# A change to a kernel

A Trainium2 kernel in raw Bass. Each change is traced through the code before it is run; then its result is given, and at the end why.

## The inputs

From the reference program:

~~~python
kernel_name = 'mk_conv_seq_d2_conv_nchw512_0d2925'
_drawn_inputs = setup_inputs
def setup_inputs(seed: int = 0):
    np.random.seed(seed)
    _w = jnp.asarray
    def _rec_inputs():
        import jax
        import jax.numpy as jnp
        _gk = jax.random.key(seed)
        x = 7.22e-05 + 1 * jax.random.normal(jax.random.fold_in(_gk, 1), (4, 512, 64, 64), jnp.float32)
        return x
    x = _rec_inputs()
    def _L0_conv_setup():
        import jax, jax.numpy as jnp
        import numpy as np
        B, C, H, W = (4, 512, 64, 64)
        CI = C // 4
        key = jax.random.key(seed)
        ks = jax.random.split(key, 9)
        s = 1.0 / np.sqrt(C)
        si = 1.0 / np.sqrt(CI)
        return {'x': jax.random.normal(ks[0], (B, C, H, W), dtype=jnp.float32), 'wq': jax.random.uniform(ks[1], (CI, C), jnp.float32, -s, s), 'bq': jax.random.uniform(ks[2], (CI,), jnp.float32, -s, s), 'wk': jax.random.uniform(ks[3], (CI, C), jnp.float32, -s, s), 'bk': jax.random.uniform(ks[4], (CI,), jnp.float32, -s, s), 'wv': jax.random.uniform(ks[5], (CI, C), jnp.float32, -s, s), 'bv': jax.random.uniform(ks[6], (CI,), jnp.float32, -s, s), 'wo': jax.random.uniform(ks[7], (C, CI), jnp.float32, -si, si), 'bo': jax.random.uniform(ks[8], (C,), jnp.float32, -si, si)}
    _L0_conv_all = _L0_conv_setup()
    _L0_conv_in = {k: v for k, v in _L0_conv_all.items() if k in ('wq', 'bq', 'wk', 'bk', 'wv', 'bv', 'wo', 'bo', )}
    del _L0_conv_all
    def _L1_conv_setup():
        import jax, jax.numpy as jnp
        import numpy as np
        CB = 4
        CD = 128
        key = jax.random.key(seed)
        kx, kw = jax.random.split(key)
        x = jax.random.normal(kx, (8, 512, 128, 128), dtype=jnp.float32)
        wc = jax.random.normal(kw, (CB, CD, CD), dtype=jnp.float32) * 0.02
        return {'x': x, 'wc': wc}
    _L1_conv_all = _L1_conv_setup()
    _L1_conv_in = {k: v for k, v in _L1_conv_all.items() if k in ('wc', )}
    del _L1_conv_all
    return {
        "x": x,
        "L0_conv_wq": _L0_conv_in["wq"],
        "L0_conv_bq": _L0_conv_in["bq"],
        "L0_conv_wk": _L0_conv_in["wk"],
        "L0_conv_bk": _L0_conv_in["bk"],
        "L0_conv_wv": _L0_conv_in["wv"],
        "L0_conv_bv": _L0_conv_in["bv"],
        "L0_conv_wo": _L0_conv_in["wo"],
        "L0_conv_bo": _L0_conv_in["bo"],
        "L1_conv_wc": _L1_conv_in["wc"],
    }
def setup_inputs(seed=0):
    import zlib
    import numpy as np
    out = dict(_drawn_inputs(seed))
    spreads = {}
    factors = {'L0_conv_bq': 4.046, 'L0_conv_bk': 8.0, 'L0_conv_bv': 3.607}
    for name, (base, spread) in spreads.items():
        noise = np.random.default_rng([zlib.crc32(name.encode()), seed]).standard_normal(out[name].shape)
        drawn = base * np.exp(spread * noise) if base else spread * noise
        out[name] = jnp.asarray(drawn.astype(out[name].dtype))
    for name, factor in factors.items():
        out[name] = (out[name] * factor).astype(out[name].dtype)
    return out
~~~

## The kernel

This version passes the check below. Lines that stand in the diff are not repeated here, as marked.

~~~python
import concourse.bass as bass
from concourse import mybir
from contextlib import ExitStack
def attention_conv_kernel(nc: bass.Bass, x: bass.AP, wq: bass.AP, bq: bass.AP, wk: bass.AP,
                          bk: bass.AP, wv: bass.AP, bv: bass.AP, wo: bass.AP, bo: bass.AP,
                          wc: bass.AP, out: bass.AP):
    fp32 = mybir.dt.float32
    fp32r = mybir.dt.float32r
    ALU = mybir.AluOpType
    ACT = mybir.ActivationFunctionType
    AX = mybir.AxisListType
    B, C, H, W = x.shape
    N = H * W
    P = 128
    CT = C // P
    QC = 512
    CHUNKS = N // QC
# ... lines 18 to 24 stand in the diff
    with ctx:
        def sb(name, shape, dt=fp32):
# ... lines 27 to 88 stand in the diff
        s_ready = sem("s_ready")
        s_saved = sem("s_saved")
# ... lines 91 to 110 stand in the diff
        block = ctx.enter_context(nc.Block())
        @block.sync
        def _(sp):
# ... lines 114 to 170 stand in the diff
                if n:
                    pe.wait_ge(setup_saved, n)
                for c in range(CT):
# ... lines 174 to 241 stand in the diff
                    if ahead:
# ... lines 243 to 283 stand in the diff
                queries(g0 + 1)
# ... lines 285 to 346 stand in the diff
            pool.memset(ident[:, :], 0.0).then_inc(ident_zero, 1)
# ... lines 348 to 363 stand in the diff
                add = dve.tensor_tensor(M_sb[:, g, :], M_sb[:, g, :], ident[:, :], ALU.add)
# ... lines 365 to 391 stand in the diff
                                         in1=q_hi[:, :].bitcast(fp32), op0=ALU.add,
                                         op1=ALU.subtract).then_inc(q_lo_done, 1)
            def running_max(p, h, g):
                if h == 0:
                    dve.wait_ge(s_saved, PAIRS * g + p + 1)
                tile = s_sb[:, p, h, :]
                if p == 0 and h == 0:
                    dve.tensor_copy(max_ps[:, :], tile).then_inc(max_done, 1)
                    return
# ... lines 401 to 447 stand in the diff
                        running_max(p, h, g0)
# ... lines 449 to 457 stand in the diff
    import numpy as _np
    import concourse.bacc as _bacc
    from concourse import mybir as _mybir
    from concourse.bass_utils import run_bass_kernel_spmd as _run
    nc = _bacc.Bacc("TRN2", target_bir_lowering=False, num_devices=1)
    arrays, args = {}, []
    for name in _INS:
        a = _np.ascontiguousarray(inputs[name])
        arrays[f"in_{name}_dram"] = a
        args.append(nc.dram_tensor(f"in_{name}_dram", a.shape, _mybir.dt.from_np(a.dtype),
                                   kind="ExternalInput").ap())
    shape = tuple(inputs["x"].shape)
    out = nc.dram_tensor("out_dram", shape, _mybir.dt.float32, kind="ExternalOutput").ap()
    attention_conv_kernel(nc, *args, out)
    r = _run(nc, [arrays], core_ids=[0])
    return r.results[0]["out_dram"]
~~~

## The check

Each version is built for the chip and then run in the instruction-level simulator with its race detector on. The run must end, and the outputs must be finite and agree with the reference within bounds. A version can fail by a data race, a semaphore race, a deadlock, NaN or inf, wrong values, a read of memory that it has not written, or a refusal by the build. The simulator fills memory that was never written with NaN and refuses most reads of bytes that still belong to an earlier tile.

## Change 1, to the kernel above

~~~diff
--- before.py
+++ after.py
@@ -18,7 +18,8 @@
     PAIRS = N // P // 2
     PT = QC // P
     RING = 4
-    assert wq.shape[0] == P and wc.shape[1] == P and CHUNKS % 2 == 0
+    SPLIT_AT = PAIRS - 6
+    assert wq.shape[0] == P and wc.shape[1] == P and PAIRS == 2 * CHUNKS and PAIRS >= 8
     x_v = x.rearrange("b (c p) h w -> p b c (h w)", p=P)
     out_v = out.rearrange("b (c p) h w -> p b c (h w)", p=P)
     ctx = ExitStack()
@@ -27,62 +28,75 @@
             return ctx.enter_context(nc.sbuf_tensor(name, shape, dt))
         def sem(name):
             return ctx.enter_context(nc.semaphore(name))
-        w_nat = sb("w_nat", [P, 3, C])
-        wT = sb("wT", [P, 3, CT, P])
-        wo_sb = sb("wo_sb", [P, CT, P])
+        wT_hi = sb("wT_hi", [P, 3, CT, P], fp32r)
+        wT_lo = sb("wT_lo", [P, 3, CT, P], fp32r)
         M_sb = sb("M_sb", [P, CT, P])
         woM = sb("woM", [P, CT, P])
         bq_c = sb("bq_c", [P, 1])
         bk_c = sb("bk_c", [P, 1])
-        bv_row = sb("bv_row", [1, P])
-        bv_all = sb("bv_all", [P, P])
+        bv_c = sb("bv_c", [P, 1])
         bo_c = sb("bo_c", [P, CT])
-        boM = sb("boM", [P, CT])
+        y_bias = sb("y_bias", [P, CT])
         ident = sb("ident", [P, P])
         ones = sb("ones", [P, P])
-        x_a = sb("x_a", [P, CT, QC])
-        x_b = sb("x_b", [P, CT, QC])
+        s_sb = sb("s_sb", [P, PAIRS, 2, QC])
+        w_nat = s_sb[:, 0:2, :, :].rearrange("p a b n -> p (a b) n")
+        wo_nat = s_sb[:, 2, 0, :].rearrange("p (g c) -> p g c", g=CT)
+        x_raw = sb("x_raw", [P, CT, QC])
+        xs_hi = sb("xs_hi", [P, CT, QC], fp32r)
+        xs_lo = sb("xs_lo", [P, CT, QC], fp32r)
         k_hi = sb("k_hi", [P, N], fp32r)
         k_lo = sb("k_lo", [P, N], fp32r)
-        v_sb = sb("v_sb", [P, N // P, P])
+        v_nat = sb("v_nat", [P, PAIRS, P])
+        v_hi = sb("v_hi", [P, PAIRS, P], fp32r)
+        v_lo = sb("v_lo", [P, PAIRS, P], fp32r)
         q_hi = sb("q_hi", [P, QC], fp32r)
         q_lo = sb("q_lo", [P, QC], fp32r)
-        s_sb = sb("s_sb", [P, PAIRS, 2, QC])
-        p_sb = sb("p_sb", [P, RING, 2, QC])
+        p_nat = sb("p_nat", [P, RING, QC])
+        p_hi = sb("p_hi", [P, RING, QC], fp32r)
+        p_lo = sb("p_lo", [P, RING, QC], fp32r)
         max_sb = sb("max_sb", [P, QC])
         max_col = sb("max_col", [P, PT])
-        max_diag = sb("max_diag", [P, PT, P])
         max_all = sb("max_all", [P, QC])
         sum_sb = sb("sum_sb", [P, QC])
+        sum2_sb = sb("sum2_sb", [P, QC])
+        rsum_col = sb("rsum_col", [P, PT])
         rsum_all = sb("rsum_all", [P, QC])
+        diag = sb("diag", [P, PT, P])
         a_sb = sb("a_sb", [P, QC])
-        y_sb = sb("y_sb", [P, CT, QC])
         def bank(name, shape):
             return ctx.enter_context(nc.psum_tensor(name, shape, fp32))
         s_ps = bank("s_ps", [P, 2, 2, QC])
         pv_ps = bank("pv_ps", [P, QC])
-        maxb_ps = bank("maxb_ps", [P, QC])
+        p_ps = bank("p_ps", [P, QC])
         sum_ps = bank("sum_ps", [P, QC])
         max_ps = bank("max_ps", [P, QC])
         q_ps = s_ps[:, 0, 0, :]
         y_ps = [s_ps[:, 0, 1, :], s_ps[:, 1, 0, :], s_ps[:, 1, 1, :], s_ps[:, 0, 0, :]]
         max_t = max_ps[:, :].rearrange("p (k j) -> p k j", k=PT)
+        diag_row = diag[:, :, :].rearrange("p k j -> p (k j)")
         w_loaded = sem("w_loaded")
         consts_ready = sem("consts_ready")
         ident_zero = sem("ident_zero")
         m_ready = sem("m_ready")
         setup_ps = sem("setup_ps")
+        setup_hi = sem("setup_hi")
         setup_saved = sem("setup_saved")
-        xkv_a = sem("xkv_a")
-        xkv_b = sem("xkv_b")
+        xkv_loaded = [sem(f"xkv_loaded{t}") for t in range(CHUNKS)]
         xq_loaded = sem("xq_loaded")
         xy_loaded = sem("xy_loaded")
         y_stored = sem("y_stored")
+        xkv_hi = sem("xkv_hi")
+        xkv_lo = sem("xkv_lo")
+        xkv_used = sem("xkv_used")
         k_ready = sem("k_ready")
         k_hi_done = sem("k_hi_done")
         k_lo_done = sem("k_lo_done")
-        v_ready = sem("v_ready")
-        v_saved = sem("v_saved")
+        v_hi_done = sem("v_hi_done")
+        v_lo_done = sem("v_lo_done")
+        v_nat_done = sem("v_nat_done")
+        xq_hi = sem("xq_hi")
+        xq_lo = sem("xq_lo")
         q_ready = sem("q_ready")
         q_hi_done = sem("q_hi_done")
         q_lo_done = sem("q_lo_done")
@@ -91,20 +105,25 @@
         max_done = sem("max_done")
         maxt_ready = sem("maxt_ready")
         maxcol_done = sem("maxcol_done")
-        diag_done = sem("diag_done")
+        maxdiag_done = sem("maxdiag_done")
         maxb_ready = sem("maxb_ready")
         maxb_saved = sem("maxb_saved")
         sub_done = sem("sub_done")
-        exp_done = sem("exp_done")
+        expn_done = sem("expn_done")
+        exps_done = sem("exps_done")
+        p_lo_done = sem("p_lo_done")
         pv_done = sem("pv_done")
         sum_done = sem("sum_done")
-        sumb_ready = sem("sumb_ready")
-        rsum_done = sem("rsum_done")
+        sum2_done = sem("sum2_done")
+        sumc_ready = sem("sumc_ready")
+        rsumcol_done = sem("rsumcol_done")
+        rsumdiag_done = sem("rsumdiag_done")
+        rsumb_ready = sem("rsumb_ready")
+        rsum_saved = sem("rsum_saved")
         a_done = sem("a_done")
-        yx_done = sem("yx_done")
         y_ready = sem("y_ready")
         y_saved = sem("y_saved")
-        SETUP_STEPS = 3 + 1 + CT + 1
+        SETUP_STEPS = 3 + CT + 1
         LOADS = 5 + 3 + CT
         LAST = PAIRS - 1
         START = 1
@@ -114,57 +133,59 @@
             sp.sem_inc(y_stored, START)
             for n, w in enumerate((wq, wk, wv)):
                 sp.dma_start(w_nat[:, n, :], w).then_inc(w_loaded, 16)
-            sp.dma_start(wo_sb[:, :, :], wo.rearrange("(g p) c -> p g c", p=P)).then_inc(w_loaded, 16)
+            sp.dma_start(wo_nat, wo.rearrange("(g p) c -> p g c", p=P)).then_inc(w_loaded, 16)
             sp.dma_start(M_sb[:, :, :], wc.rearrange("g j k -> j g k")).then_inc(w_loaded, 16)
-            sp.dma_start(bq_c[:, :], bq.rearrange("(p a) -> p a", a=1)).then_inc(w_loaded, 16)
-            sp.dma_start(bk_c[:, :], bk.rearrange("(p a) -> p a", a=1)).then_inc(w_loaded, 16)
-            sp.dma_start(bv_row[:, :], bv.rearrange("(a p) -> a p", a=1)).then_inc(w_loaded, 16)
+            for column, bias in ((bq_c, bq), (bk_c, bk), (bv_c, bv)):
+                sp.dma_start(column[:, :], bias.rearrange("(p a) -> p a", a=1)).then_inc(w_loaded, 16)
             for g in range(CT):
                 sp.dma_start(bo_c[:, g:g + 1], bo[g * P:(g + 1) * P].rearrange("(p a) -> p a", a=1))\
                   .then_inc(w_loaded, 16)
             def x_chunk(b, t):
                 return x_v[:, bass.ds(b, 1), :, bass.ds(t * QC, QC)].rearrange("p a c n -> p (a c) n")
-            def load_q(b, t, g):
-                if g is not None:
-                    sp.wait_ge(q_ready, START + g)
-                sp.dma_start(x_a[:, :, :], x_chunk(b, t)).then_inc(xq_loaded, 16)
-            def load_y(b, t, g):
-                if g is not None:
-                    sp.wait_ge(yx_done, START + g)
-                sp.dma_start(x_b[:, :, :], x_chunk(b, t)).then_inc(xy_loaded, 16)
+            def load_kv(b, n):
+                sp.dma_start(s_sb[:, 2 * n:2 * n + 2, :, :].rearrange("p a b n -> p (a b) n"),
+                             x_chunk(b, n)).then_inc(xkv_loaded[n], 16)
+            def load_q(b, t):
+                sp.dma_start(x_raw[:, :, :], x_chunk(b, t)).then_inc(xq_loaded, 16)
+            def load_y(b, t):
+                sp.dma_start(x_raw[:, :, :], x_chunk(b, t)).then_inc(xy_loaded, 16)
             def store(b, t, g):
                 sp.wait_ge(y_saved, START + CT * (g + 1))
                 sp.dma_start(out_v[:, bass.ds(b, 1), :, bass.ds(t * QC, QC)]
-                             .rearrange("p a c n -> p (a c) n"), y_sb[:, :, :]).then_inc(y_stored, 16)
-            with sp.Fori(0, B) as b:
+                             .rearrange("p a c n -> p (a c) n"), x_raw[:, :, :]).then_inc(y_stored, 16)
+            def image(b, last):
                 g0 = b * CHUNKS
-                sp.wait_ge(q_ready, START + g0)
-                sp.dma_start(x_a[:, :, :], x_chunk(b, 0)).then_inc(xkv_a, 16)
-                sp.wait_ge(yx_done, START + g0)
-                sp.dma_start(x_b[:, :, :], x_chunk(b, 1)).then_inc(xkv_b, 16)
-                for n in range(2, CHUNKS, 2):
-                    sp.wait_ge(v_ready, g0 + n - 1)
-                    sp.dma_start(x_a[:, :, :], x_chunk(b, n)).then_inc(xkv_a, 16)
-                    sp.wait_ge(v_ready, g0 + n)
-                    sp.dma_start(x_b[:, :, :], x_chunk(b, n + 1)).then_inc(xkv_b, 16)
-                sp.wait_ge(v_ready, g0 + CHUNKS - 1)
-                load_q(b, 0, None)
-                sp.wait_ge(v_ready, g0 + CHUNKS)
-                load_y(b, 0, None)
-                load_q(b, 1, g0 + 1)
+                sp.wait_ge(y_stored, START + 16 * g0)
+                load_q(b, 0)
+                sp.wait_ge(xq_lo, CT * (g0 + 1))
+                load_q(b, 1)
                 with sp.Fori(0, CHUNKS - 2) as t:
                     g = g0 + t
-                    load_q(b, t + 2, g + 2)
-                    load_y(b, t + 1, g + 1)
+                    sp.wait_ge(xq_lo, CT * (g + 2))
+                    sp.wait_ge(y_stored, START + 16 * g)
+                    load_q(b, t + 2)
+                    sp.wait_ge(xq_lo, CT * (g + 3))
+                    load_y(b, t)
                     store(b, t, g)
-                load_y(b, CHUNKS - 1, g0 + CHUNKS - 1)
-                store(b, CHUNKS - 2, g0 + CHUNKS - 2)
-                store(b, CHUNKS - 1, g0 + CHUNKS - 1)
+                for t in range(CHUNKS - 2, CHUNKS):
+                    g = g0 + t
+                    sp.wait_ge(y_stored, START + 16 * g)
+                    load_y(b, t)
+                    if t == CHUNKS - 1 and not last:
+                        for n in range(CHUNKS):
+                            sp.wait_ge(exps_done, PAIRS * g + 2 * n + 2)
+                            load_kv(b + 1, n)
+                    store(b, t, g)
+            sp.wait_ge(setup_saved, SETUP_STEPS)
+            for n in range(CHUNKS):
+                load_kv(0, n)
+            with sp.Fori(0, B - 1) as b:
+                image(b, False)
+            image(B - 1, True)
             sp.wait_ge(y_stored, START + 16 * B * CHUNKS)
         @block.tensor
         def _(pe):
             pe.sem_inc(q_ready, START)
-            pe.sem_inc(yx_done, START)
             pe.wait_ge(w_loaded, 16 * LOADS)
             pe.wait_ge(consts_ready, 2)
             for n in range(3):
@@ -174,68 +195,91 @@
                     mm = pe.transpose(max_ps[:, c * P:(c + 1) * P], w_nat[:, n, c * P:(c + 1) * P],
                                       ident[:, :])
                 mm.then_inc(setup_ps, 1)
-            pe.wait_ge(setup_saved, 3)
-            pe.matmul(max_ps[:, 0:P], ones[0:1, :], bv_row[:, :], start=True, stop=True)\
-              .then_inc(setup_ps, 1)
             pe.wait_ge(m_ready, 1)
             for g in range(CT):
-                pe.wait_ge(setup_saved, 4 + g)
-                pe.matmul(max_ps[:, 0:P], wo_sb[:, g, :], M_sb[:, g, :], start=True, stop=True)\
+                pe.wait_ge(setup_saved, 3 + g)
+                pe.matmul(max_ps[:, 0:P], wo_nat[:, g, :], M_sb[:, g, :], start=True, stop=True)\
                   .then_inc(setup_ps, 1)
-            pe.wait_ge(setup_saved, 4 + CT)
+            pe.wait_ge(setup_saved, 3 + CT)
             for g in range(CT):
-                mm = pe.matmul(max_ps[:, g:g + 1], M_sb[:, g, :], bo_c[:, g:g + 1], start=True, stop=True)
+                pe.matmul(max_ps[:, g:g + 1], woM[:, g, :], bv_c[:, :], start=True, stop=False)
+                mm = pe.matmul(max_ps[:, g:g + 1], M_sb[:, g, :], bo_c[:, g:g + 1],
+                               start=False, stop=True)
             mm.then_inc(setup_ps, 1)
             pe.wait_ge(setup_saved, SETUP_STEPS)
-            def keys_values(u, n, xs):
-                pe.wait_ge(k_lo_done, START + n)
-                for c in range(CT):
-                    mm = pe.matmul(s_ps[:, u, 0, :], wT[:, 1, c, :], xs[:, c, :],
-                                   start=(c == 0), stop=(c == CT - 1))
-                mm.then_inc(k_ready, 1)
-                pe.wait_ge(v_saved, START + n)
-                for k in range(PT):
-                    for c in range(CT):
-                        mm = pe.matmul(s_ps[:, u, 1, k * P:(k + 1) * P], xs[:, c, k * P:(k + 1) * P],
-                                       wT[:, 2, c, :], start=(c == 0), stop=(c == CT - 1))
-                mm.then_inc(v_ready, 1)
+            def split_product(o, a_lo, a_hi, b_lo, b_hi, start, stop, **more):
+                pe.matmul(o, a_lo, b_hi, start=start, stop=False, **more)
+                pe.matmul(o, a_hi, b_lo, start=False, stop=False, **more)
+                return pe.matmul(o, a_hi, b_hi, start=False, stop=stop, **more)
+            def keys_values(t, n):
+                u = t % 2
+                if t >= 2:
+                    pe.wait_ge(k_lo_done, n - 1)
+                    pe.wait_ge(v_lo_done, n - 1)
+                    pe.wait_ge(v_nat_done, n - 1)
+                for c in range(CT):
+                    pe.wait_ge(xkv_lo, CT * n + c + 1)
+                    x_lo, x_hi = xs_lo[:, c, :], xs_hi[:, c, :]
+                    mm = split_product(s_ps[:, u, 0, :], wT_lo[:, 1, c, :], wT_hi[:, 1, c, :], x_lo, x_hi,
+                                       start=(c == 0), stop=(c == CT - 1))
+                    if c == CT - 1:
+                        mm.then_inc(k_ready, 1)
+                    for k in range(PT):
+                        block_k = slice(k * P, (k + 1) * P)
+                        mm = split_product(s_ps[:, u, 1, block_k], x_lo[:, block_k], x_hi[:, block_k],
+                                           wT_lo[:, 2, c, :], wT_hi[:, 2, c, :],
+                                           start=(c == 0 and k == 0), stop=(c == CT - 1),
+                                           skip_group_check=True)
+                    mm.then_inc(xkv_used, 1)
             def queries(g):
-                pe.wait_ge(xq_loaded, 16 * (g + 1))
-                for c in range(CT):
-                    mm = pe.matmul(q_ps, wT[:, 0, c, :], x_a[:, c, :], start=(c == 0), stop=(c == CT - 1))
+                for c in range(CT):
+                    pe.wait_ge(xq_lo, CT * g + c + 1)
+                    mm = split_product(q_ps, wT_lo[:, 0, c, :], wT_hi[:, 0, c, :], xs_lo[:, c, :],
+                                       xs_hi[:, c, :], start=(c == 0), stop=(c == CT - 1))
                 mm.then_inc(q_ready, 1)
             def scores(p, g):
                 if p >= 2:
                     pe.wait_ge(s_saved, PAIRS * g + p - 1)
                 for h in range(2):
-                    key = (2 * p + h) * P
-                    o = s_ps[:, p % 2, h, :]
-                    pe.matmul(o, k_lo[:, key:key + P], q_hi[:, :], start=True, stop=False)
-                    pe.matmul(o, k_hi[:, key:key + P], q_lo[:, :], start=False, stop=False)
-                    mm = pe.matmul(o, k_hi[:, key:key + P], q_hi[:, :], start=False, stop=True)
+                    keys = slice((2 * p + h) * P, (2 * p + h + 1) * P)
+                    mm = split_product(s_ps[:, p % 2, h, :], k_lo[:, keys], k_hi[:, keys],
+                                       q_lo[:, :], q_hi[:, :], start=True, stop=True)
                 mm.then_inc(s_ready, 1)
             def values(p, g):
-                pe.wait_ge(exp_done, PAIRS * g + p + 1)
-                for h in range(2):
-                    mm = pe.matmul(pv_ps[:, :], v_sb[:, 2 * p + h, :], p_sb[:, p % RING, h, :],
-                                   start=(p == 0 and h == 0), stop=(p == LAST and h == 1))
-                mm.then_inc(pv_done, 1)
+                r = p % RING
+                pe.wait_ge(expn_done, PAIRS * g + p + 1)
+                pe.matmul(pv_ps[:, :], v_nat[:, p, :], p_nat[:, r, :], start=(p == 0), stop=False)
+                pe.wait_ge(p_lo_done, PAIRS * g + p + 1)
+                split_product(pv_ps[:, :], v_lo[:, p, :], v_hi[:, p, :], p_lo[:, r, :], p_hi[:, r, :],
+                              start=False, stop=(p == LAST)).then_inc(pv_done, 1)
             def max_transpose(g):
                 pe.wait_ge(max_done, 2 * PAIRS * (g + 1))
                 for k in range(PT):
                     mm = pe.transpose(max_t[:, k, :], max_sb[:, k * P:(k + 1) * P], ident[:, :])
                 mm.then_inc(maxt_ready, 1)
             def max_broadcast(g):
-                pe.wait_ge(diag_done, g + 1)
-                pe.matmul(maxb_ps[:, :], ones[:, :], max_diag[:, :, :].rearrange("p k j -> p (k j)"),
-                          start=True, stop=True).then_inc(maxb_ready, 1)
-            def sum_broadcast(g):
-                pe.wait_ge(sum_done, 2 * PAIRS * (g + 1))
-                pe.matmul(sum_ps[:, :], ones[:, :], sum_sb[:, :], start=True, stop=True)\
-                  .then_inc(sumb_ready, 1)
-            def chunk(g, ahead, project):
+                pe.wait_ge(maxdiag_done, g + 1)
+                pe.matmul(max_ps[:, :], ones[:, :], diag_row, start=True, stop=True)\
+                  .then_inc(maxb_ready, 1)
+            def sum_columns(g):
+                pe.wait_ge(sum_done, PAIRS * (g + 1))
+                pe.wait_ge(sum2_done, PAIRS * (g + 1))
+                for k in range(PT):
+                    queries_k = slice(k * P, (k + 1) * P)
+                    pe.matmul(sum_ps[:, k:k + 1], sum_sb[:, queries_k], ones[:, 0:1],
+                              start=True, stop=False)
+                    mm = pe.matmul(sum_ps[:, k:k + 1], sum2_sb[:, queries_k], ones[:, 0:1],
+                                   start=False, stop=True)
+                mm.then_inc(sumc_ready, 1)
+            def rsum_broadcast(g):
+                pe.wait_ge(rsumdiag_done, g + 1)
+                pe.matmul(sum_ps[:, :], ones[:, :], diag_row, start=True, stop=True)\
+                  .then_inc(rsumb_ready, 1)
+            def chunk(g, ahead, project, renew):
                 if ahead:
                     pe.wait_ge(q_lo_done, g + 2)
+                    pe.wait_ge(y_saved, START + CT * g)
+                elif renew:
                     pe.wait_ge(y_saved, START + CT * g)
                 pe.wait_ge(a_done, START + g)
                 for p in range(PAIRS):
@@ -243,41 +287,44 @@
                         scores(p, g + 1)
                     if p:
                         values(p - 1, g)
+                        if renew and p % 2 == 0:
+                            keys_values(p // 2 - 1, g + 1 + p // 2 - 1)
                 if project:
                     pe.wait_ge(s_saved, PAIRS * (g + 2) - 1)
                     queries(g + 2)
                 values(LAST, g)
                 if ahead:
                     max_transpose(g + 1)
-                sum_broadcast(g)
+                sum_columns(g)
+                if renew:
+                    keys_values(CHUNKS - 1, g + CHUNKS)
+                    pe.wait_ge(k_lo_done, g + 1 + CHUNKS)
+                    pe.wait_ge(v_lo_done, g + 1 + CHUNKS)
+                    pe.wait_ge(v_nat_done, g + 1 + CHUNKS)
+                if ahead:
+                    pe.wait_ge(s_saved, PAIRS * (g + 2))
                 pe.wait_ge(xy_loaded, 16 * (g + 1))
-                if ahead:
-                    pe.wait_ge(s_saved, PAIRS * (g + 2))
-                pe.matmul(y_ps[0], M_sb[:, 0, :], x_b[:, 0, :], start=True, stop=False)
+                pe.matmul(y_ps[0], M_sb[:, 0, :], x_raw[:, 0, :], start=True, stop=False)
                 if ahead:
                     max_broadcast(g + 1)
+                pe.matmul(y_ps[1], M_sb[:, 1, :], x_raw[:, 1, :], start=True, stop=False)
+                rsum_broadcast(g)
                 if project:
                     pe.wait_ge(q_lo_done, g + 3)
-                for c in range(1, CT):
-                    mm = pe.matmul(y_ps[c], M_sb[:, c, :], x_b[:, c, :], start=True, stop=False)
-                mm.then_inc(yx_done, 1)
+                for c in range(2, CT):
+                    pe.matmul(y_ps[c], M_sb[:, c, :], x_raw[:, c, :], start=True, stop=False)
                 pe.wait_ge(a_done, START + g + 1)
                 for c in range(CT):
                     pe.matmul(y_ps[c], woM[:, c, :], a_sb[:, :], start=False, stop=True)\
                       .then_inc(y_ready, 1)
-            with pe.Fori(0, B) as b:
+            def image(b, last):
                 g0 = b * CHUNKS
-                with pe.Fori(0, CHUNKS // 2) as i:
-                    n = g0 + 2 * i
-                    pe.wait_ge(y_saved, START + CT * g0)
-                    pe.wait_ge(xkv_a, (b * (CHUNKS // 2) + i + 1) * 16)
-                    keys_values(0, n, x_a)
-                    pe.wait_ge(xkv_b, (b * (CHUNKS // 2) + i + 1) * 16)
-                    keys_values(1, n + 1, x_b)
-                pe.wait_ge(k_lo_done, START + g0 + CHUNKS)
-                pe.wait_ge(v_saved, START + g0 + CHUNKS)
+                pe.wait_ge(k_lo_done, g0 + CHUNKS)
+                pe.wait_ge(y_saved, START + CT * g0)
                 queries(g0)
                 pe.wait_ge(q_lo_done, g0 + 1)
+                pe.wait_ge(v_lo_done, g0 + CHUNKS)
+                pe.wait_ge(v_nat_done, g0 + CHUNKS)
                 for p in range(PAIRS):
                     scores(p, g0)
                 pe.wait_ge(s_saved, PAIRS * (g0 + 1) - 1)
@@ -285,62 +332,111 @@
                 max_transpose(g0)
                 max_broadcast(g0)
                 with pe.Fori(0, CHUNKS - 2) as t:
-                    chunk(g0 + t, True, True)
-                chunk(g0 + CHUNKS - 2, True, False)
-                chunk(g0 + CHUNKS - 1, False, False)
+                    chunk(g0 + t, True, True, False)
+                chunk(g0 + CHUNKS - 2, True, False, False)
+                chunk(g0 + CHUNKS - 1, False, False, not last)
+            for t in range(CHUNKS):
+                keys_values(t, t)
+            with pe.Fori(0, B - 1) as b:
+                image(b, False)
+            image(B - 1, True)
         @block.scalar
         def _(act):
             act.sem_inc(y_saved, START)
-            def keys(u, n, i):
+            def split_x_kv(t, image, n):
+                act.wait_ge(xkv_loaded[t], 16 * (image + 1))
+                for c in range(CT):
+                    if t:
+                        act.wait_ge(xkv_used, CT * (n - 1) + c + 1)
+                    act.activation(xs_hi[:, c, :], s_sb[:, 2 * t + c // 2, c % 2, :], ACT.Copy)\
+                       .then_inc(xkv_hi, 1)
+            def keys_values(t, n):
+                u = t % 2
                 act.wait_ge(k_ready, n + 1)
-                act.activation(k_hi[:, bass.ds((2 * i + u) * QC, QC)], s_ps[:, u, 0, :], ACT.Identity,
+                act.activation(k_hi[:, t * QC:(t + 1) * QC], s_ps[:, u, 0, :], ACT.Identity,
                                bias=bk_c[:, :]).then_inc(k_hi_done, 1)
+                v_blocks = s_ps[:, u, 1, :].rearrange("p (a h c) -> p a h c", h=2, c=P)
+                act.wait_ge(xkv_used, CT * (n + 1))
+                act.activation(v_hi[:, 2 * t:2 * t + 2, :], v_blocks[:, :, 1, :], ACT.Copy)\
+                   .then_inc(v_hi_done, 1)
+                act.activation(v_nat[:, 2 * t:2 * t + 2, :], v_blocks[:, :, 0, :], ACT.Copy)\
+                   .then_inc(v_nat_done, 1)
+            def split_x(c, g):
+                act.wait_ge(xq_loaded, 16 * (g + 1))
+                act.activation(xs_hi[:, c, :], x_raw[:, c, :], ACT.Copy).then_inc(xq_hi, 1)
             def queries(g):
                 act.wait_ge(q_ready, START + g + 1)
                 act.activation(q_hi[:, :], q_ps, ACT.Identity, bias=bq_c[:, :]).then_inc(q_hi_done, 1)
             def scores(p, g, over=None):
                 act.wait_ge(s_ready, PAIRS * g + p + 1)
                 if over is not None:
-                    act.wait_ge(exp_done, PAIRS * over + p + 1)
+                    act.wait_ge(exps_done, PAIRS * over + p + 1)
                 act.activation(s_sb[:, p, :, :], s_ps[:, p % 2, :, :], ACT.Copy).then_inc(s_saved, 1)
-            def exps(p, g):
+            def exp_whole(p, g):
                 act.wait_ge(sub_done, PAIRS * g + p + 1)
                 if p >= RING:
                     act.wait_ge(pv_done, PAIRS * g + p - RING + 1)
-                    act.wait_ge(sum_done, 2 * (PAIRS * g + p - RING + 1))
-                act.activation(p_sb[:, p % RING, :, :], s_sb[:, p, :, :], ACT.Exp).then_inc(exp_done, 1)
+                    act.wait_ge(sum_done, PAIRS * g + p - RING + 1)
+                act.activation(p_nat[:, p % RING, :], s_sb[:, p, 0, :], ACT.Exp).then_inc(expn_done, 1)
+            def exp_split(p, g):
+                act.activation(p_hi[:, p % RING, :], s_sb[:, p, 1, :], ACT.Exp)
+                if p:
+                    act.wait_ge(sum2_done, PAIRS * g + p)
+                act.activation(p_ps[:, :], s_sb[:, p, 1, :], ACT.Exp).then_inc(exps_done, 1)
             def max_broadcast(g):
                 act.wait_ge(maxb_ready, g + 1)
-                act.activation(max_all[:, :], maxb_ps[:, :], ACT.Copy).then_inc(maxb_saved, 1)
-            def chunk(g, ahead, project):
+                act.activation(max_all[:, :], max_ps[:, :], ACT.Copy).then_inc(maxb_saved, 1)
+            def chunk(g, ahead, project, renew):
                 for p in range(PAIRS):
-                    exps(p, g)
-                    if ahead:
-                        scores(p, g + 1, over=g)
+                    exp_whole(p, g)
+                    if ahead and p:
+                        scores(p - 1, g + 1, over=g)
+                    exp_split(p, g)
+                    if project and SPLIT_AT <= p < SPLIT_AT + CT:
+                        split_x(p - SPLIT_AT, g + 2)
+                    if renew is not None and p % 2 == 1:
+                        t = p // 2
+                        if t:
+                            keys_values(t - 1, g + 1 + t - 1)
+                        split_x_kv(t, renew, g + 1 + t)
+                if ahead:
+                    scores(LAST, g + 1, over=g)
                 if project:
                     queries(g + 2)
+                if renew is not None:
+                    keys_values(CHUNKS - 1, g + CHUNKS)
                 if ahead:
                     max_broadcast(g + 1)
-                act.wait_ge(y_stored, START + 16 * g)
+                act.wait_ge(rsumb_ready, g + 1)
+                act.activation(rsum_all[:, :], sum_ps[:, :], ACT.Copy).then_inc(rsum_saved, 1)
                 for c in range(CT):
                     act.wait_ge(y_ready, CT * g + c + 1)
-                    act.activation(y_sb[:, c, :], y_ps[c], ACT.Gelu, bias=boM[:, c:c + 1])\
+                    act.activation(x_raw[:, c, :], y_ps[c], ACT.Gelu, bias=y_bias[:, c:c + 1])\
                        .then_inc(y_saved, 1)
-            act.wait_ge(setup_saved, SETUP_STEPS)
-            with act.Fori(0, B) as b:
+            def image(b, last):
                 g0 = b * CHUNKS
-                with act.Fori(0, CHUNKS // 2) as i:
-                    keys(0, g0 + 2 * i, i)
-                    keys(1, g0 + 2 * i + 1, i)
+                for c in range(CT):
+                    split_x(c, g0)
                 queries(g0)
                 for p in range(PAIRS):
                     scores(p, g0)
+                    if p < CT:
+                        split_x(p, g0 + 1)
                 queries(g0 + 1)
                 max_broadcast(g0)
                 with act.Fori(0, CHUNKS - 2) as t:
-                    chunk(g0 + t, True, True)
-                chunk(g0 + CHUNKS - 2, True, False)
-                chunk(g0 + CHUNKS - 1, False, False)
+                    chunk(g0 + t, True, True, None)
+                chunk(g0 + CHUNKS - 2, True, False, None)
+                chunk(g0 + CHUNKS - 1, False, False, None if last else b + 1)
+            act.wait_ge(setup_saved, SETUP_STEPS)
+            for t in range(CHUNKS):
+                split_x_kv(t, 0, t)
+                if t:
+                    keys_values(t - 1, t - 1)
+            keys_values(CHUNKS - 1, CHUNKS - 1)
+            with act.Fori(0, B - 1) as b:
+                image(b, False)
+            image(B - 1, True)
         @block.gpsimd
         def _(pool):
             pool.memset(ones[:, :], 1.0).then_inc(consts_ready, 1)
@@ -348,16 +444,30 @@
             pool.wait_ge(ident_zero, 1)
             pool.affine_select(out=ident[:, :], in_=ident[:, :], compare_op=ALU.not_equal, fill=1.0,
                                base=0, pattern=[[-1, P]], channel_multiplier=1).then_inc(consts_ready, 1)
-            with pool.Fori(0, B * CHUNKS) as g:
+            def split_x(c, g):
+                pool.wait_ge(xq_hi, CT * g + c + 1)
+                pool.tensor_tensor(xs_lo[:, c, :], x_raw[:, c, :], xs_hi[:, c, :].bitcast(fp32),
+                                   ALU.subtract).then_inc(xq_lo, 1)
+            def chunk(g, project):
                 pool.wait_ge(maxb_saved, g + 1)
                 for p in range(PAIRS):
                     pool.tensor_tensor(s_sb[:, p, :, :], s_sb[:, p, :, :],
                                        max_all[:, None, :].broadcast_to([P, 2, QC]), ALU.subtract)\
                         .then_inc(sub_done, 1)
+                    if project and SPLIT_AT <= p < SPLIT_AT + CT:
+                        split_x(p - SPLIT_AT, g + 2)
+            with pool.Fori(0, B) as b:
+                g0 = b * CHUNKS
+                for g in (g0, g0 + 1):
+                    for c in range(CT):
+                        split_x(c, g)
+                with pool.Fori(0, CHUNKS - 2) as t:
+                    chunk(g0 + t, True)
+                chunk(g0 + CHUNKS - 2, False)
+                chunk(g0 + CHUNKS - 1, False)
         @block.vector
         def _(dve):
-            for free in (k_lo_done, v_saved, a_done):
-                dve.sem_inc(free, START)
+            dve.sem_inc(a_done, START)
             dve.wait_ge(consts_ready, 2)
             dve.wait_ge(w_loaded, 16 * LOADS)
             for g in range(CT):
@@ -365,27 +475,34 @@
             add.then_inc(m_ready, 1)
             for n in range(3):
                 dve.wait_ge(setup_ps, n + 1)
-                dve.tensor_copy(wT[:, n, :, :].rearrange("p c o -> p (c o)"), max_ps[:, :])\
-                   .then_inc(setup_saved, 1)
-            dve.wait_ge(setup_ps, 4)
-            dve.tensor_copy(bv_all[:, :], max_ps[:, 0:P]).then_inc(setup_saved, 1)
+                hi = wT_hi[:, n, :, :].rearrange("p c o -> p (c o)")
+                dve.tensor_copy(hi, max_ps[:, :]).then_inc(setup_hi, 1)
+                dve.wait_ge(setup_hi, n + 1)
+                dve.tensor_tensor(wT_lo[:, n, :, :].rearrange("p c o -> p (c o)"), max_ps[:, :],
+                                  hi.bitcast(fp32), ALU.subtract).then_inc(setup_saved, 1)
             for g in range(CT):
-                dve.wait_ge(setup_ps, 5 + g)
+                dve.wait_ge(setup_ps, 4 + g)
                 dve.tensor_copy(woM[:, g, :], max_ps[:, 0:P]).then_inc(setup_saved, 1)
-            dve.wait_ge(setup_ps, 5 + CT)
-            dve.tensor_copy(boM[:, :], max_ps[:, 0:CT]).then_inc(setup_saved, 1)
-            dve.wait_ge(setup_saved, SETUP_STEPS)
-            def keys(u, n, i):
+            dve.wait_ge(setup_ps, 4 + CT)
+            dve.tensor_copy(y_bias[:, :], max_ps[:, 0:CT]).then_inc(setup_saved, 1)
+            def split_x_kv(t, n):
+                for c in range(CT):
+                    dve.wait_ge(xkv_hi, CT * n + c + 1)
+                    dve.tensor_tensor(xs_lo[:, c, :], s_sb[:, 2 * t + c // 2, c % 2, :],
+                                      xs_hi[:, c, :].bitcast(fp32), ALU.subtract).then_inc(xkv_lo, 1)
+            def keys_values(t, n):
+                u = t % 2
                 dve.wait_ge(k_hi_done, n + 1)
-                cols = bass.ds((2 * i + u) * QC, QC)
+                cols = slice(t * QC, (t + 1) * QC)
                 dve.scalar_tensor_tensor(out=k_lo[:, cols], in0=s_ps[:, u, 0, :], scalar=bk_c[:, :],
                                          in1=k_hi[:, cols].bitcast(fp32), op0=ALU.add,
                                          op1=ALU.subtract).then_inc(k_lo_done, 1)
-            def values(u, n, i):
-                dve.wait_ge(v_ready, n + 1)
-                dve.tensor_tensor(v_sb[:, bass.ds((2 * i + u) * PT, PT), :],
-                                  s_ps[:, u, 1, :].rearrange("p (k c) -> p k c", k=PT),
-                                  bv_all[:, None, :].broadcast_to([P, PT, P]), ALU.add).then_inc(v_saved, 1)
+                dve.wait_ge(v_hi_done, n + 1)
+                dve.wait_ge(v_nat_done, n + 1)
+                v_blocks = s_ps[:, u, 1, :].rearrange("p (a h c) -> p a h c", h=2, c=P)
+                dve.tensor_tensor(v_lo[:, 2 * t:2 * t + 2, :], v_blocks[:, :, 1, :],
+                                  v_hi[:, 2 * t:2 * t + 2, :].bitcast(fp32), ALU.subtract)\
+                   .then_inc(v_lo_done, 1)
             def queries(g):
                 dve.wait_ge(q_hi_done, g + 1)
                 dve.scalar_tensor_tensor(out=q_lo[:, :], in0=q_ps, scalar=bq_c[:, :],
@@ -401,47 +518,75 @@
                 dve.wait_ge(max_done, 2 * (PAIRS * g + p) + h)
                 to = max_sb if (p == LAST and h == 1) else max_ps
                 dve.tensor_tensor(to[:, :], tile, max_ps[:, :], ALU.max).then_inc(max_done, 1)
-            def running_sum(p, h, g):
-                if h == 0:
-                    dve.wait_ge(exp_done, PAIRS * g + p + 1)
-                tile = p_sb[:, p % RING, h, :]
-                if p == 0 and h == 0:
+            def sum_whole(p, g):
+                dve.wait_ge(expn_done, PAIRS * g + p + 1)
+                tile = p_nat[:, p % RING, :]
+                if p == 0:
                     dve.tensor_copy(sum_ps[:, :], tile).then_inc(sum_done, 1)
                     return
-                dve.wait_ge(sum_done, 2 * (PAIRS * g + p) + h)
-                to = sum_sb if (p == LAST and h == 1) else sum_ps
+                dve.wait_ge(sum_done, PAIRS * g + p)
+                to = sum_sb if p == LAST else sum_ps
                 dve.tensor_tensor(to[:, :], tile, sum_ps[:, :], ALU.add).then_inc(sum_done, 1)
+            def rest_of_split(p, g):
+                dve.wait_ge(exps_done, PAIRS * g + p + 1)
+                if p >= RING:
+                    dve.wait_ge(pv_done, PAIRS * g + p - RING + 1)
+                dve.tensor_tensor(p_lo[:, p % RING, :], p_ps[:, :], p_hi[:, p % RING, :].bitcast(fp32),
+                                  ALU.subtract).then_inc(p_lo_done, 1)
+            def sum_split(p, g):
+                if p == 0:
+                    dve.tensor_copy(sum2_sb[:, :], p_ps[:, :]).then_inc(sum2_done, 1)
+                    return
+                dve.wait_ge(sum2_done, PAIRS * g + p)
+                dve.tensor_tensor(sum2_sb[:, :], p_ps[:, :], sum2_sb[:, :], ALU.add)\
+                   .then_inc(sum2_done, 1)
+            def to_diagonal(column, done):
+                dve.tensor_tensor(diag[:, :, :], ident[:, None, :].broadcast_to([P, PT, P]),
+                                  column[:, :, None].broadcast_to([P, PT, P]), ALU.mult)\
+                   .then_inc(done, 1)
             def max_columns(g):
                 dve.wait_ge(maxt_ready, g + 1)
                 dve.tensor_reduce(max_col[:, :], max_t, AX.X, ALU.max).then_inc(maxcol_done, 1)
                 dve.wait_ge(maxcol_done, g + 1)
-                for k in range(PT):
-                    put = dve.tensor_scalar(max_diag[:, k, :], ident[:, :], max_col[:, k:k + 1], None,
-                                            ALU.mult)
-                put.then_inc(diag_done, 1)
+                to_diagonal(max_col, maxdiag_done)
+            def rsum_columns(g, ahead):
+                dve.wait_ge(sumc_ready, g + 1)
+                dve.reciprocal(rsum_col[:, :], sum_ps[:, 0:PT]).then_inc(rsumcol_done, 1)
+                dve.wait_ge(rsumcol_done, g + 1)
+                if ahead:
+                    dve.wait_ge(maxb_ready, g + 2)
+                to_diagonal(rsum_col, rsumdiag_done)
             def normalise(g):
-                dve.wait_ge(sumb_ready, g + 1)
-                dve.reciprocal(rsum_all[:, :], sum_ps[:, :]).then_inc(rsum_done, 1)
-                dve.wait_ge(rsum_done, g + 1)
+                dve.wait_ge(rsum_saved, g + 1)
                 dve.wait_ge(pv_done, PAIRS * (g + 1))
                 dve.tensor_tensor(a_sb[:, :], pv_ps[:, :], rsum_all[:, :], ALU.mult).then_inc(a_done, 1)
-            def chunk(g, ahead, project):
+            def chunk(g, ahead, project, renew):
                 for p in range(PAIRS):
-                    for h in range(2):
-                        running_sum(p, h, g)
-                        if ahead:
-                            running_max(p, h, g + 1)
+                    sum_whole(p, g)
+                    if ahead and p:
+                        running_max(p - 1, 0, g + 1)
+                    rest_of_split(p, g)
+                    if ahead and p:
+                        running_max(p - 1, 1, g + 1)
+                    sum_split(p, g)
+                    if renew and p % 2 == 1:
+                        t = p // 2
+                        if t:
+                            keys_values(t - 1, g + 1 + t - 1)
+                        split_x_kv(t, g + 1 + t)
+                if ahead:
+                    running_max(LAST, 0, g + 1)
+                    running_max(LAST, 1, g + 1)
                 if project:
                     queries(g + 2)
                 if ahead:
                     max_columns(g + 1)
+                if renew:
+                    keys_values(CHUNKS - 1, g + CHUNKS)
+                rsum_columns(g, ahead)
                 normalise(g)
-            with dve.Fori(0, B) as b:
+            def image(b, last):
                 g0 = b * CHUNKS
-                with dve.Fori(0, CHUNKS // 2) as i:
-                    for u in range(2):
-                        keys(u, g0 + 2 * i + u, i)
-                        values(u, g0 + 2 * i + u, i)
                 queries(g0)
                 for p in range(PAIRS):
                     for h in range(2):
@@ -449,9 +594,17 @@
                 queries(g0 + 1)
                 max_columns(g0)
                 with dve.Fori(0, CHUNKS - 2) as t:
-                    chunk(g0 + t, True, True)
-                chunk(g0 + CHUNKS - 2, True, False)
-                chunk(g0 + CHUNKS - 1, False, False)
+                    chunk(g0 + t, True, True, False)
+                chunk(g0 + CHUNKS - 2, True, False, False)
+                chunk(g0 + CHUNKS - 1, False, False, not last)
+            for t in range(CHUNKS):
+                split_x_kv(t, t)
+                if t:
+                    keys_values(t - 1, t - 1)
+            keys_values(CHUNKS - 1, CHUNKS - 1)
+            with dve.Fori(0, B - 1) as b:
+                image(b, False)
+            image(B - 1, True)
 _INS = ["x", "L0_conv_wq", "L0_conv_bq", "L0_conv_wk", "L0_conv_bk", "L0_conv_wv", "L0_conv_bv",
         "L0_conv_wo", "L0_conv_bo", "L1_conv_wc"]
 def kernel(**inputs):
~~~

### Trace

1. The hunks, in order.
 - Constants: `SPLIT_AT = PAIRS - 6`, new assert.
 - Buffers: weights, x, v and p become hi/lo pairs. `w_nat` and `wo_nat` become views of `s_sb`. `x_raw` replaces `x_a`, `x_b` and `y_sb`. `diag` is shared by two uses, and `p_ps` replaces `maxb_ps`.
 - Semaphores: per-chunk `xkv_loaded`, and many new counters without START.
 - sync: `load_kv` into `s_sb`, with loads and stores sharing `x_raw`.
 - tensor: setup, `split_product`, `keys_values`, `values`, `sum_columns`, `rsum_broadcast`, and `renew` in the last chunk of an image.
 - scalar: splits, three exps per pair, gelu into `x_raw`.
 - gpsimd: `xs_lo` for queries.
 - vector: kv splits, two sums, diagonals.

2. Space. N=4096, PAIRS=16, CHUNKS=8. In bytes per partition: wT pair 12288, M and woM 4096, ident and ones 1024, `s_sb` 65536, x three 24576, k pair 32768, v three 24576, q pair 4096, p three 24576, seven [P,512]-sized buffers 14336 (`max_sb`, `max_all`, `sum_sb`, `sum2_sb`, `rsum_all`, `diag`, `a_sb`). The sum is 207872. Seven small tensors, even at 32 bytes each, add 224, giving 208096. The Trainium skill's SBUF page gives about 208 KiB usable, 212992. It fits, by about 4.8 KiB. PSUM: `s_ps` 4 banks plus four single banks makes 8. The semaphores number a few dozen of the 256 on the core, of which some are reserved.

3. Setup. Do `w_nat` or `wo_nat` outlive their bytes? They fill pairs 0, 1 and half of 2; the only later writer at that stage is `load_kv`, after `sp.wait_ge(setup_saved, SETUP_STEPS)`, 8. DVE produces 3 + 4 + 1 = 8. PE waits for 3+g before each woM product and 7 before the bias. DVE waits 4+g and 8 on `setup_ps`, whose total is 8. `hi` is read back after `setup_hi`. Closed.
 The bias: woM is [c,k], so `woM` against `bv_c` gives the value bias at the output, valid because the softmax weights sum to 1. `M_sb` against `bo_c` adds the former `boM`.

4. Layout of v. Block k of chunk t is key block 4t+k, pair 2t+k//2, half k%2. `v_blocks[:, :, 0, :]` goes to `v_nat`, half 1 to `v_hi`/`v_lo`. `exp_whole` uses half 0 and pairs with `v_nat`; `exp_split` uses half 1. Scores use keys `(2 * p + h) * P`. Consistent.

5. Zero region: `start=(c == 0 and k == 0)` for four column groups in one bank. The skill's PSUM page says that `first_mm` clears the bits of the whole bank, and a later matmul without it overwrites where the bit is clear. Blocks k=1..3 therefore overwrite at their first product and accumulate after. K lies in another bank. In `sum_columns` each column's group is complete before the next start, and data are not cleared. Correct.

6. First kv pass. n=0: ACT waits `xkv_loaded[0]` 16, writes `xs_hi`; DVE waits `xkv_hi` c+1, writes `xs_lo`; PE waits `xkv_lo`. n=1: ACT waits `xkv_used` c+1 before overwriting `xs_hi`, and DVE follows ACT. n=2: PE reuses u=0 after all three done counts reach 1, meaning chunk 0. n=7: they must reach 6, chunk 5. Does ACT reading v collide with PE? ACT waits `xkv_used` CT*(n+1), the end of the chunk; DVE waits `v_nat_done` before reading that bank. Closed.

7. `x_raw` has three uses. Image start: `y_stored` START+16*g0, then load q0; `xq_lo` 4(g0+1) is raised by Pool, which follows ACT's `xq_hi`, so both readers are done before q1. Trip t=0: wait `xq_lo` 4(g+2) and the previous store, load q2; wait 4(g+3), load y0; store after y_saved START+4(g+1). Trip t=5 loads q7, then y5. t=6 and 7 load only y. One load is ever in flight per counter.
 Gelu overwrites `x_raw` column c after `y_ready`; all four x matmuls precede every `y_ready` on PE, and MATMULs complete in program order per the skill's TensorE page. Safe.

8. Does the wait for q cycle? In chunk g at p=10..13, ACT splits column p-10 after `exp_split(p)`; Pool does so after sub p. ACT at p=11 needs sub 11, behind Pool's split 0, which needs ACT's split 0 at p=10, earlier. The load needs only the store of g-1. `load_y` needs splits through p=13, and PE needs y only after its loop. No cycle. `xs_hi` is free, since ACT has passed `queries(g+1)`.

9. p ring. Slot reuse at p=4: `pv_done` 1 and `sum_done` 1 (relative to PAIRS*g). `p_hi` has no increment of its own, but the following ACT write to `p_ps` carries `exps_done`, on a strictly FIFO engine. Is DVE finished with `p_hi` of p-4? `p_lo_done` precedes `pv_done`. `p_ps` is rewritten after `sum2_done` 16g+p, the sum of p-1, which follows `rest_of_split` on DVE. At p=0 of the next chunk, ACT has passed `rsumb_ready`, behind PE's wait for all sums. Closed.

10. Steady order at p: ACT runs exp_whole(p), scores(p-1), exp_split(p); DVE runs sum_whole(p), max(p-1), rest(p), sum_split(p); PE runs scores(p), values(p-1). ACT at p needs s_ready of p-1, behind values(p-3), behind DVE's trip p-3. PE's scores(p) needs s_saved of p-2, from ACT's trip p-1. At p=15 and the tail, scores(LAST) and then queries follow the same sequence. No cycle appears.

11. `max_ps` and `diag`. `max_ps` now serves the running maximum, transposes and broadcast. Could running_max(0, g+1) overwrite the broadcast of g? ACT copies it to `max_all` before any exp of chunk g, and DVE's `expn_done` wait orders it. `diag`: the reciprocal diagonal waits `maxb_ready` g+2, the max broadcast of g+1; the next max diagonal follows `normalise`, which waited `rsum_saved`. `sum_ps` is restarted only after that too.

12. Renewal in the last chunk, g = g0+7. `load_kv(b + 1, n)` waits `exps_done` for pair 2n+1, so both pairs are consumed. PE's kv(t) comes at p=2t+2, after values(2t+1), so v of pairs 2t and 2t+1 is free; ACT writes v after `xkv_used`. k is free, because scores of g ended in chunk g-1. ACT at p=2t+1 waits for kv(t-1), which PE issues at p=2t; DVE's order matches. t=7 is finished after `sum_columns`, and PE waits all three counts g+9 before using `s_ps` for y. Initially `y_saved` START+CT*g frees the former y banks. The sync queue loads y7 before the kv loads and stores after: no cycle. The last image has `last` true and no renewal.

13. Operands. Each DVE instruction has at most one PSUM tensor input (`p_ps` with `p_hi`, `s_ps` with `v_hi`). Pool touches only SBUF. Matmul outputs are within one bank. `pv_ps` mixes an fp32 product with fp32r products in one group; accumulation is fp32 and the Trainium skill does not say otherwise.

14. Nothing is found that fails. The riskiest new access is the kv load over `s_sb` during the last chunk, closed by `sp.wait_ge(exps_done, PAIRS * g + 2 * n + 2)`. Remaining risk: the narrow SBUF margin and an unseen builder rule on the mixed-dtype group. The forecast is a pass.

Verdict before the run: it passes the check (chance of passing: 83 in 100).

### Result

The version passed the check.

## Why change 1 passed

A near version failed with a semaphore race:

~~~text
SemaphoreRace: Activation (I-3410) waits for semaphore $107 xkv_loaded >= 16, which can be met by SP (I-66) (incremented it to 16) and also by SP (I-73) (incremented it to 128): on hardware the wait may pass after either.
~~~

From that version to this one:

~~~diff
--- before.py
+++ after.py
@@ -83,5 +83,5 @@
         setup_hi = sem("setup_hi")
         setup_saved = sem("setup_saved")
-        xkv_loaded = sem("xkv_loaded")
+        xkv_loaded = [sem(f"xkv_loaded{t}") for t in range(CHUNKS)]
         xq_loaded = sem("xq_loaded")
         xy_loaded = sem("xy_loaded")
@@ -145,5 +145,5 @@
             def load_kv(b, n):
                 sp.dma_start(s_sb[:, 2 * n:2 * n + 2, :, :].rearrange("p a b n -> p (a b) n"),
-                             x_chunk(b, n)).then_inc(xkv_loaded, 16)
+                             x_chunk(b, n)).then_inc(xkv_loaded[n], 16)
             def load_q(b, t):
                 sp.dma_start(x_raw[:, :, :], x_chunk(b, t)).then_inc(xq_loaded, 16)
@@ -344,6 +344,6 @@
         def _(act):
             act.sem_inc(y_saved, START)
-            def split_x_kv(t, n):
-                act.wait_ge(xkv_loaded, 16 * (n + 1))
+            def split_x_kv(t, image, n):
+                act.wait_ge(xkv_loaded[t], 16 * (image + 1))
                 for c in range(CT):
                     if t:
@@ -395,14 +395,14 @@
                     if project and SPLIT_AT <= p < SPLIT_AT + CT:
                         split_x(p - SPLIT_AT, g + 2)
-                    if renew and p % 2 == 1:
+                    if renew is not None and p % 2 == 1:
                         t = p // 2
                         if t:
                             keys_values(t - 1, g + 1 + t - 1)
-                        split_x_kv(t, g + 1 + t)
+                        split_x_kv(t, renew, g + 1 + t)
                 if ahead:
                     scores(LAST, g + 1, over=g)
                 if project:
                     queries(g + 2)
-                if renew:
+                if renew is not None:
                     keys_values(CHUNKS - 1, g + CHUNKS)
                 if ahead:
@@ -426,10 +426,10 @@
                 max_broadcast(g0)
                 with act.Fori(0, CHUNKS - 2) as t:
-                    chunk(g0 + t, True, True, False)
-                chunk(g0 + CHUNKS - 2, True, False, False)
-                chunk(g0 + CHUNKS - 1, False, False, not last)
+                    chunk(g0 + t, True, True, None)
+                chunk(g0 + CHUNKS - 2, True, False, None)
+                chunk(g0 + CHUNKS - 1, False, False, None if last else b + 1)
             act.wait_ge(setup_saved, SETUP_STEPS)
             for t in range(CHUNKS):
-                split_x_kv(t, t)
+                split_x_kv(t, 0, t)
                 if t:
                     keys_values(t - 1, t - 1)
~~~

The place most easily broken is the signal that an x chunk has landed in `s_sb`. SP issues eight loads with no wait between them: `for n in range(CHUNKS): load_kv(0, n)`. The line that keeps it right is `xkv_loaded = [sem(f"xkv_loaded{t}") for t in range(CHUNKS)]`, with `.then_inc(xkv_loaded[n], 16)` and `act.wait_ge(xkv_loaded[t], 16 * (image + 1))`.

The near version had one `xkv_loaded` for all eight. Its message names the Activation wait `>= 16`, which SP (I-66) meets at 16 and SP (I-73) also meets at 128. 128 is 8 × 16, so these are likely the first and the eighth load.

The rule comes from the message and from the Trainium skill's DMA page. The 16 engines finish independently, so increments of later loads can fill the count before an earlier load has landed: one semaphore per in-flight slot, where a wait counts only some of the loads in flight.

With the list, each semaphore has one load in flight. The next image's load of chunk n waits for `exps_done` at `PAIRS * g + 2 * n + 2`. ACT raises that after its earlier wait on `xkv_loaded[n]`. A chip run of the shared semaphore is not run; the DMA page reports stale reads from such sharing.

The trace in hindsight. The forecast was right. Step 6 follows `xkv_loaded[0]` at 16, and step 12 finds the `exps_done` gate, but no step asks why eight ungated loads need eight semaphores. Step 7's "One load is ever in flight per counter" is argued for `x_raw` only. The pass therefore rested partly on an unexamined risk.

Step 8 is false in "The load needs only the store of g-1": `load_q(b, t + 2)` also follows `sp.wait_ge(xq_lo, CT * (g + 2))`. Those splits belong to an earlier chunk or the image's opening, so no cycle results.

Two smaller slips change no conclusion. In step 3 the weights do not fill pair 1: only `w_nat` rows 0 to 2 are loaded, so its second half stays unwritten. In step 10 DVE runs `running_max(p - 1, 1, g + 1)` after `rest_of_split(p, g)`, not before it.

The space sum recounts to 208096 against about 208 KiB, leaving about 4,700 bytes. The result settles step 14's doubts: the build accepted the margin and the mixed fp32/fp32r group.

To carry over. When a change issues several DMAs without waits between them, check that each has its own semaphore, or that every wait on a shared one counts them all, as `pe.wait_ge(w_loaded, 16 * LOADS)` does. Check also that a semaphore's next DMA is ordered after the consumer's wait for the previous one, or after the increments which that wait counts.
